# A change to a kernel

A Trainium2 kernel in raw Bass. Each change is traced through the code before it is run; then its result is given, and at the end why.

## The inputs

From the reference program:

~~~python
kernel_name = 'mk_conv_preact_d2_conv_nchw1024_40ef30'
~~~

The reference program's inputs, by name, type and shape:

~~~text
x: float32 [16, 1024, 64, 64]
L0_conv_w_qkv: float32 [768, 1024]
L0_conv_temperature: float32 [8, 1, 1]
L0_conv_w_proj: float32 [1024, 256]
L0_conv_bn_gamma: float32 [1024]
L0_conv_bn_beta: float32 [1024]
L1_conv_w1: float32 [32, 32]
L1_conv_b1: float32 [32]
L1_conv_gn_gamma: float32 [32]
L1_conv_gn_beta: float32 [32]
L1_conv_w_dw: float32 [32, 1, 3, 3]
L1_conv_b_dw: float32 [32]
L1_conv_w_pw: float32 [32, 32]
L1_conv_b_pw: float32 [32]
L1_conv_w_fp: float32 [32, 32]
L1_conv_b_fp: float32 [32]
~~~

## The kernel

This version passes the check below. Parts that the changes do not touch are left out, as marked.

~~~python
import math
from contextlib import ExitStack
import numpy as np
import concourse.bass as bass
from concourse import mybir
F32 = mybir.dt.float32
BF16 = mybir.dt.bfloat16
ALU = mybir.AluOpType
ACT = mybir.ActivationFunctionType
AX = mybir.AxisListType
B, CH, H, W = 16, 1024, 64, 64
PIX = H * W
P = 128
TPB = CH // P
NT = B * TPB
# ... lines 16 to 23 left out
HH = H // 2
def constants():
# ... lines 26 to 42 left out
    c["turn"] = np.einsum("gh,nm->gnmh", np.eye(NG), np.eye(GC)).reshape(P, P)
# ... lines 44 to 84 left out
ARG_ROWS = [0, 1, 3, 2]
PAIRS = HEADS // 2
TURN = P + 9 * NG
FILL_PAIRS = [2, 0, 2, 0, 1, 2]
TURN_FILLS = [(0, 6), (6, 6), (12, 6), (18, 6), (24, 6), (30, 2)]
class Steps:
    def __init__(self, sem, names):
        self.sem, self.names, self.pos = sem, names, 0
    def done(self, name):
        assert self.names[self.pos] == name, (self.names[self.pos], name)
        self.pos = (self.pos + 1) % len(self.names)
        return self.sem
    def at(self, i, name):
        return i * len(self.names) + self.names.index(name) + 1
def begun(i):
    return not isinstance(i, int) or i >= 0
def build(nc, a, out):
# ... lines 102 to 104 left out
    low3 = nc.dram_tensor("low3", [3, 18 * PW, NT, P], BF16, kind="Internal").ap()
    col_sums = nc.dram_tensor("col_sums", [NT, 2, P, W], F32, kind="Internal").ap()
    map_turn = nc.dram_tensor("map_turn", [2, HH, NG, 2, W], F32, kind="Internal").ap()
    with ctx:
# ... lines 109 to 134 left out
        turn = sb("turn", TURN)
# ... lines 136 to 146 left out
        at = [0]
        def carve(cols, dt=F32, parts=P):
            n = cols if dt == F32 else cols // 2
            v = arena[0:parts, at[0]:at[0] + n]
            at[0] += n
            assert at[0] <= ARENA, at[0]
            return v if dt == F32 else v.bitcast(BF16)
# ... lines 154 to 158 left out
        xr = [carve(PIX) for _ in range(XR)]
        wq = carve(TPB * 3 * TD).rearrange("p (t o) -> p t o", t=TPB)
        pooled = [carve(TPB * LOW).rearrange("p (t l) -> p t l", t=TPB) for _ in range(2)]
        st = [carve(2 * TPB) for _ in range(2)]
# ... lines 163 to 168 left out
        vt = [carve(2 * TD).rearrange("p (m d) -> p m d", m=2) for _ in range(2)]
# ... lines 170 to 177 left out
        junk1 = carve(PIX, BF16)
        fours = [carve(PH * W) for _ in range(4)]
        colx = carve(TPB * W).rearrange("p (t w) -> p t w", t=TPB)
        at[0] = mark
# ... lines 182 to 185 left out
        assert at[0] <= mark + XR * PIX
# ... lines 187 to 189 left out
        bmean, bvar = carve(CH), carve(CH)
        ob = [carve(2 * LOW).rearrange("p (o l) -> p o l", o=2) for _ in range(2)]
        ylow = [carve(CH) for _ in range(4)]
        part = [[carve(CH, BF16) for _ in range(3)] for _ in range(4)]
        ones = carve(P)
        zc = [carve(CH) for _ in range(2)]
# ... lines 196 to 202 stand in the diff
        TP = carve(9 * 34 * NG).rearrange("p (t h g) -> p t h g", t=9, g=NG)
        AH = carve(PIX).rearrange("p (n t k) -> p n t k", t=4, k=32)
        MAG = carve(P * KW // 2).rearrange("p (j n k) -> p j n k", j=2, k=KW)
        SQ = [carve(1024).rearrange("p (j r n k) -> p j r n k", j=2, r=2, k=32) for _ in range(2)]
        SQN = carve(P).rearrange("p (j r n) -> p j r n", j=2, r=2)
        FMS = carve(P)
        TS = carve(P)
        SIG = [carve(1024) for _ in range(4)]
        JUNK = carve(PIX, BF16)
# ... lines 212 to 216 left out
        MEAN = carve(2)
# ... lines 218 to 220 left out
        SHW = [carve(P) for _ in range(2)]
        PAR = [carve(32) for _ in range(2)]
# ... lines 223 to 231 left out
        vector_setup = steps("vector_setup", ["eps", "wfp", "zero", "sel", "selw", "max", "rsum", "s1", "p", "wp9", "taps", "c0", "c1", "wts0", "argw", "half0", "half1"])
# ... lines 233 to 244 left out
        vector_imagestats = steps("vector_imagestats", ["mean", "msq", "var0", "rstd", "shift"])
# ... lines 246 to 251 left out
        tensor_head = steps("tensor_head", ["turn", "out"])
        vector_head = steps("vector_head", ["max", "copy"])
        scalar_head = steps("scalar_head", ["exp"])
        tensor_image_end = steps("tensor_image_end", ["turn", "ko", "back", "cov"])
# ... lines 256 to 263 left out
        tensor_bn = steps("tensor_bn", ["z", "mean", "sq"])
        scalar_bn = steps("scalar_bn", ["std0", "std1"])
        vector_ob = steps("vector_ob", ["ob"])
        vector_add = steps("vector_add", ["c0", "c1"])
# ... lines 268 to 276 left out
        vector_front = steps("vector_front", [f"add{q}" for q in range(4)]
                             + ["both", "mean", "msq", "var", "shift", "std", "r64", "offset"] + [f"gx{q}" for q in (0, 3, 1, 2)])
# ... lines 279 to 298 left out
        vector_back = steps("vector_back", ["mean"] + [f"mul{q}" for q in (0, 2, 1, 3)])
        vector_out = steps("vector_out", [f"mean{q}" for q in range(4)])
# ... lines 301 to 308 left out
        def _(sp):
# ... lines 310 to 314 left out
            sp.dma_start(turn[:, 0:P], a["c_turn"]).then_inc(cst, 16)
# ... lines 316 to 334 left out
            with sp.Fori(1, B) as b:
# ... lines 336 to 377 left out
            def load_x(i):
                if begun(i - 1):
                    sp.wait_ge(vector_front.sem, vector_front.at(i - 1, "gx2"))
                sp.dma_start(XS, x_tiles[i]).then_inc(x_landed, 16)
# ... lines 382 to 395 left out
            def store_quarter(i, q):
                sp.wait_ge(vector_out.sem, vector_out.at(i, f"mean{q}"))
                r = ARG_ROWS[q]
                sp.dma_start(out_tiles[i][:, r * 1024:(r + 1) * 1024], SIG[r]).then_inc(stored[r], 16)
            def period(i, u, load=True, new=True):
                if new:
                    load_columns(i + 1)
                if load:
                    load_low(i + 2, u)
                map_out(i, 0)
                if load:
                    load_x(i + 2)
                map_in(i, 0)
                map_out(i, 1)
                map_in(i, 1)
                if begun(i - 1):
                    for q in range(4):
                        store_quarter(i - 1, q)
# ... lines 414 to 417 left out
            period(0, 0)
            period(1, 1)
            with sp.Fori(1, NT // 2 - 1) as pr:
                period(2 * pr, 0)
                period(2 * pr + 1, 1)
            period(NT - 2, 0, load=False)
            period(NT - 1, 1, load=False, new=False)
            for q in range(4):
                store_quarter(NT - 1, q)
            for q in range(4):
                sp.wait_ge(stored[q], 16 * NT)
        @block.gpsimd
        def _(pool):
# ... lines 431 to 447 left out
            with pool.Fori(1, B) as b:
# ... lines 449 to 462 left out
            def front_root(i, u):
                pool.wait_ge(vector_front.sem, vector_front.at(i, "var"))
                pool.tensor_tensor(PAR[u][:, 6:7], PAR[u][:, 4:5], POWER, op=ALU.pow).then_inc(pool_front.done("rstd"), 1)
# ... lines 466 to 468 left out
            def period(i, u, new=True):
                if new:
                    front_root(i + 1, 1 - u)
                gate_root(i)
            front_root(0, 0)
            with pool.Fori(0, NT // 2 - 1) as pr:
                period(2 * pr, 0)
                period(2 * pr + 1, 1)
            period(NT - 2, 0)
            period(NT - 1, 1, new=False)
        @block.scalar
        def _(act):
# ... lines 481 to 505 left out
            def squares_qk(b):
                act.wait_ge(tensor_qkv.sem, tensor_qkv.at(b, "qk"))
                if begun(b - 2):
                    act.wait_ge(tensor_image_end.sem, tensor_image_end.at(b - 2, "turn"))
# ... lines 510 to 520 left out
            def exponentials(b, p):
                k = b * PAIRS + p
                act.wait_ge(vector_head.sem, vector_head.at(k, "max"))
                if begun(k - 1):
                    act.wait_ge(tensor_head.sem, tensor_head.at(k - 1, "turn"))
# ... lines 526 to 570 left out
            with act.Fori(1, B // 2 - 1) as pr:
                image_period(2 * pr, 0)
                image_period(2 * pr + 1, 1)
# ... lines 574 to 607 left out
            def front(i, u, q):
# ... lines 609 to 611 left out
                act.activation(JUNK[:, 1024 * q:1024 * q + 1024], XS[:, 1024 * q:1024 * q + 1024],
                               ACT.Square, accum_out=PAR[u][:, 17 + 2 * q:18 + 2 * q]).then_inc(scalar_front.done(f"sq{q}"), 1)
            def gate_columns(i, u):
                act.wait_ge(tensor_gate.sem, tensor_gate.at(i, "cols"))
                act.activation(SHW[u][:, 64:128], bank[7][:, 128:192], ACT.Tanh, bias=half[:, 0:1],
                               scale=0.5).then_inc(scalar_gate.done("sigc"), 1)
# ... lines 618 to 621 left out
            def gate_stats(i, new):
                act.wait_ge(vector_gate.sem, vector_gate.at(i, "gated"))
                act.wait_ge(scalar_front.sem, scalar_front.at(i + 1 if new else i, "sq3"))
# ... lines 625 to 630 left out
            def turned(i, u, before=None):
                for k, (c0, n) in enumerate(TURN_FILLS):
# ... lines 633 to 638 left out
                    act.activation(TP[:, :, 1 + c0:1 + c0 + n, :].rearrange("p t (a h) g -> p a h t g", h=m),
                                   src[:, :, :, P:TURN].rearrange("p a h (t g) -> p a h t g", g=NG), ACT.Copy).then_inc(scalar_turn.done(f"t{k}"), 1)
                    act.activation(XT[:, :, c0:c0 + n, :].rearrange("p q (a h) e -> p a h q e", h=m),
                                   src[:, :, :, 0:P].rearrange("p a h (q e) -> p a h q e", e=2),
                                   ACT.Copy).then_inc(scalar_turn.done(f"a{k}"), 1)
                    if k == 1:
                        gate_columns(i, u)
# ... lines 646 to 671 left out
            def squares(i, k):
                act.wait_ge(tensor_spectrum.sem, tensor_spectrum.at(i, f"d{k}"))
                if k >= 2:
                    act.wait_ge(vector_spectrum.sem, vector_spectrum.at(i, f"d{k - 2}"))
                elif begun(i - 1):
                    act.wait_ge(vector_spectrum.sem, vector_spectrum.at(i - 1, f"d{k + 2}"))
                act.activation(SQ[k % 2].rearrange("p j r n k -> p (j r n k)"), pair[k % 3][:, :],
                               ACT.Square).then_inc(scalar_spectrum.done(f"d{k}"), 1)
# ... lines 680 to 694 left out
            def sigmoid(i, q):
                act.wait_ge(tensor_back.sem, tensor_back.at(i, f"arg{q}"))
                r = ARG_ROWS[q]
                if begun(i - 1):
                    act.wait_ge(stored[r], 16 * (i))
                rows = SIG[r].rearrange("p (h w) -> p h w", w=W)
                act.activation(rows if r < 2 else rows[:, ::-1, :], pair[1 + q % 2][:, :].rearrange("p (h w) -> p h w", w=W),
                               ACT.Tanh, bias=half[:, 1:2], scale=0.5).then_inc(scalar_back.done(f"sig{q}"), 1)
            def period(i, u, new=True):
                back = begun(i - 1)
                rows_done(i, 0)
                gate_softmax(i)
                if new:
                    front(i + 1, 1 - u, 0)
                rows_done(i, 1)
                if new:
                    front(i + 1, 1 - u, 1)
                rows_done(i, 2)
                rows_done(i, 3)
                if new:
                    front(i + 1, 1 - u, 2)
                    front(i + 1, 1 - u, 3)
                gate_rows(i, u)
                if back:
                    sigmoid(i - 1, 0)
                    sigmoid(i - 1, 1)
                squares(i, 0)
                if back:
                    sigmoid(i - 1, 2)
                    sigmoid(i - 1, 3)
                nyquist(i)
                squares(i, 1)
                gate_stats(i, new)
                for k in range(2, 4):
                    squares(i, k)
                if new:
                    turned(i + 1, 1 - u, i)
                else:
                    root(i, 0)
                    root(i, 1)
                    group_sums(i)
                    frequencies(i)
                    frequency_map(i)
# ... lines 738 to 740 left out
            period(0, 0)
            period(1, 1)
            with act.Fori(1, NT // 2 - 1) as pr:
                period(2 * pr, 0)
                period(2 * pr + 1, 1)
            period(NT - 2, 0)
            period(NT - 1, 1, new=False)
            for q in range(4):
                sigmoid(NT - 1, q)
        @block.vector
        def _(dve):
# ... lines 752 to 754 left out
            dve.tensor_reduce(cw[:, 32:33], cw[:, 0:32], axis=AX.X, op=ALU.add).then_inc(vector_setup.done("wfp"), 1)
# ... lines 756 to 762 left out
            dve.tensor_reduce(cw[:, 33:34], beta_row[:, :], axis=AX.X, op=ALU.max,
# ... lines 764 to 773 left out
            dve.tensor_tensor(turn[:, P:TURN].rearrange("p (t g) -> p t g", g=NG),
                              cw[:, 52:61].unsqueeze(2).to_broadcast([P, 9, NG]),
                              gsel[:, :].unsqueeze(1).to_broadcast([P, 9, NG]), op=ALU.mult).then_inc(vector_setup.done("taps"), 1)
            dve.tensor_tensor(cw[:, 36:37], cw[:, 35:36], colw[:, BPW:BPW + 1], op=ALU.mult).then_inc(vector_setup.done("c0"), 1)
            dve.wait_ge(vector_setup.sem, vector_setup.at(0, "c0"))
# ... lines 779 to 785 left out
            def pool1(b, s, u):
# ... lines 787 to 791 left out
                dve.tensor_reduce(pooled[u][:, s, :], fours[s % 4].rearrange("p (l e) -> p l e", e=4),
                                  axis=AX.X, op=ALU.add).then_inc(vector_pool.done("pool"), 1)
                if s == 0 and begun(b - 1):
                    dve.wait_ge(cx_stored, 16 * b)
                dve.tensor_reduce(colx[:, s, :], fours[s % 4].rearrange("p (r w) -> p w r", r=PH),
                                  axis=AX.X, op=ALU.add).then_inc(vector_pool.done("cols"), 1)
                dve.wait_ge(vector_pool.sem, vector_pool.at(n, "cols"))
                dve.tensor_reduce(st[u][:, s:s + 1], colx[:, s, :], axis=AX.X, op=ALU.add).then_inc(vector_pool.done("sum"), 1)
            def image_variance(b):
                dve.wait_ge(tensor_imagestats.sem, tensor_imagestats.at(b, "stats"))
                n = 1.0 / (GC * PIX)
                dve.tensor_scalar(gn[:, 0:8], bank[6][:, 32:40], n, None, ALU.mult).then_inc(vector_imagestats.done("mean"), 1)
                dve.wait_ge(vector_imagestats.sem, vector_imagestats.at(b, "mean"))
# ... lines 805 to 838 left out
            def head_max(b, p):
                dve.wait_ge(tensor_scores.sem, tensor_scores.at(b * PAIRS + p, "scores"))
                dve.tensor_reduce(hmax, pair[2][:, :].rearrange("p (k m) -> p k m", k=4), axis=AX.X,
                                  op=ALU.max, negate=True).then_inc(vector_head.done("max"), 1)
            def head_copy(b, p):
                k = b * PAIRS + p
                dve.wait_ge(tensor_head.sem, tensor_head.at(k, "turn"))
# ... lines 846 to 856 left out
            def end_scale(b):
                dve.wait_ge(tensor_image_end.sem, tensor_image_end.at(b, "turn"))
# ... lines 859 to 863 left out
            def end_turned(b):
                dve.wait_ge(tensor_image_end.sem, tensor_image_end.at(b, "ko"))
                dve.tensor_copy(ko, bank[7][:, :].rearrange("p (l d) -> p l d", l=2)).then_inc(vector_image_end.done("ko"), 1)
                dve.wait_ge(tensor_image_end.sem, tensor_image_end.at(b, "back"))
# ... lines 868 to 876 left out
            def osum_part(k):
                o, (b0, b1) = k % 2, ((0, 7), (7, 14), (14, 16))[k // 2]
                dve.tensor_reduce(osum[:, o, b0 * PW:b1 * PW].rearrange("p (b w) -> p b w", w=PW),
                                  oall[:, o, b0:b1, :].rearrange("p b (h w) -> p b w h", h=PH),
                                  axis=AX.X, op=ALU.add).then_inc(vector_bn.done(f"osum{k}"), 1)
# ... lines 882 to 941 left out
            with dve.Fori(1, B // 2 - 1) as pr:
                image_period(2 * pr, 0)
                image_period(2 * pr + 1, 1)
# ... lines 945 to 959 left out
            dve.tensor_reduce(omean, osum, axis=AX.X, op=ALU.add).then_inc(vector_bn.done("omean0"), 1)
# ... lines 961 to 972 left out
            dve.wait_ge(tensor_bn.sem, tensor_bn.at(0, "mean"))
            for c in range(2):
                dve.tensor_copy(bmean[:, c * 512:c * 512 + 512], bank[4 + c][:, :]).then_inc(vector_bn.done(f"mean{c}"), 1)
# ... lines 976 to 979 left out
            for c in range(2):
                s = slice(c * 512, c * 512 + 512)
                dve.scalar_tensor_tensor(bvar[:, s], bank[6 + c][:, :], 1.0 / (B * PIX), ylow[0][:, s], op0=ALU.mult,
# ... lines 983 to 1036 left out
            def natural_rows(t, q):
                rows = t.rearrange("p (h s w) -> p h s w", h=HH, s=2)
                if q < 2:
                    return rows[:, 16 * q:16 * q + 16, 0, :]
                top = 63 - 16 * q
                return rows[:, top::-1, 1, :] if top == 15 else rows[:, top:top - 16:-1, 1, :]
            def add_low(i, u, q):
# ... lines 1044 to 1047 left out
                dve.scalar_tensor_tensor(XS[:, s], XS[:, s], 1.0, pair[0][:, :], op0=ALU.mult, op1=ALU.add,
                                         accum_out=PAR[u][:, 16 + 2 * q:17 + 2 * q]).then_inc(vector_front.done(f"add{q}"), 1)
            def variance(i, u):
                par = PAR[u]
                dve.wait_ge(tensor_front.sem, tensor_front.at(i, "stats"))
                if begun(i - 2):
                    dve.wait_ge(vector_back.sem, vector_back.at(i - 2, "mean"))
                n = 1.0 / (GC * PIX)
                dve.tensor_reduce(par[:, 10:12], bank[7][:, 0:8].rearrange("p (q k) -> p k q", k=2), axis=AX.X,
                                  op=ALU.add).then_inc(vector_front.done("both"), 1)
                dve.wait_ge(vector_front.sem, vector_front.at(i, "both"))
                dve.tensor_scalar(par[:, 2:3], par[:, 10:11], n, None, ALU.mult).then_inc(vector_front.done("mean"), 1)
                dve.wait_ge(vector_front.sem, vector_front.at(i, "mean"))
                dve.tensor_scalar(par[:, 3:4], par[:, 2:3], par[:, 2:3], -EPS, ALU.mult, ALU.add).then_inc(vector_front.done("msq"), 1)
                dve.wait_ge(vector_front.sem, vector_front.at(i, "msq"))
                dve.scalar_tensor_tensor(par[:, 4:5], par[:, 11:12], n, par[:, 3:4], op0=ALU.mult,
                                         op1=ALU.subtract).then_inc(vector_front.done("var"), 1)
            def normalise(i, u):
                par = PAR[u]
                dve.wait_ge(pool_front.sem, pool_front.at(i, "rstd"))
                if begun(i - 2):
                    dve.wait_ge(vector_back.sem, vector_back.at(i - 2, "mean"))
                dve.scalar_tensor_tensor(par[:, 7:8], par[:, 2:3], -1.0, par[:, 6:7], op0=ALU.mult,
                                         op1=ALU.mult).then_inc(vector_front.done("shift"), 1)
                dve.tensor_tensor(par[:, 5:6], par[:, 4:5], par[:, 6:7], op=ALU.mult).then_inc(vector_front.done("std"), 1)
# ... lines 1073 to 1090 stand in the diff
                dve.tensor_reduce(EDGE[:, 2::-2], grid[:, 0:2, :], axis=AX.X, op=ALU.add).then_inc(vector_gate.done("edges0"), 1)
                dve.tensor_reduce(EDGE[:, 5:2:-2], grid[:, :, 0:64:63].rearrange("p h w -> p w h"), axis=AX.X,
                                  op=ALU.add).then_inc(vector_gate.done("edges1"), 1)
                dve.tensor_reduce(SM[:, 20:21], par[:, 16:24:2], axis=AX.X, op=ALU.add).then_inc(vector_gate.done("tot"), 1)
                dve.wait_ge(vector_gate.sem, vector_gate.at(i, "tot"))
                dve.scalar_tensor_tensor(SM[:, 21:22], par[:, 2:3], -float(PIX), SM[:, 20:21], op0=ALU.mult,
                                         op1=ALU.add).then_inc(vector_gate.done("tot0"), 1)
                dve.wait_ge(vector_gate.sem, vector_gate.at(i, "tot0"))
                dve.tensor_tensor(SM[:, 22:23], SM[:, 21:22], par[:, 6:7], op=ALU.mult).then_inc(vector_gate.done("tot1"), 1)
                fq = FR[:, 0:9].rearrange("p (a b) -> p a b", a=3)
                dve.tensor_tensor(fq, EDGE[:, 0:3].unsqueeze(2).to_broadcast([P, 3, 3]),
                                  EDGE[:, 3:6].unsqueeze(1).to_broadcast([P, 3, 3]), op=ALU.add).then_inc(vector_gate.done("f0"), 1)
                dve.wait_ge(vector_gate.sem, vector_gate.at(i, "f0"))
                dve.tensor_scalar(FR[:, 0:9], FR[:, 0:9], -1.0, SM[:, 22:23], ALU.mult, ALU.add).then_inc(vector_gate.done("f1"), 1)
                dve.wait_ge(vector_gate.sem, vector_gate.at(i, "f1"))
                corner = fq[:, ::2, ::2]
                dve.scalar_tensor_tensor(corner, grid[:, 1::-1, ::-63], 1.0, corner, op0=ALU.mult,
                                         op1=ALU.add).then_inc(vector_gate.done("corner"), 1)
                dve.wait_ge(vector_gate.sem, vector_gate.at(i, "corner"))
                dve.tensor_tensor(FR[:, 16:25], FR[:, 0:9], wdw[:, :], op=ALU.mult).then_inc(vector_gate.done("fw"), 1)
                dve.wait_ge(vector_gate.sem, vector_gate.at(i, "fw"))
                dve.tensor_reduce(SM[:, 7:8], FR[:, 16:25], axis=AX.X, op=ALU.add).then_inc(vector_gate.done("dw"), 1)
                dve.wait_ge(vector_gate.sem, vector_gate.at(i, "dw"))
                dve.tensor_scalar(SM[:, 8:9], SM[:, 7:8], 1.0 / PIX, colw[:, BDW:BDW + 1], ALU.mult,
                                  ALU.add).then_inc(vector_gate.done("dwb"), 1)
            def column_sums(i, u):
                par = PAR[u]
# ... lines 1118 to 1120 left out
                dve.wait_ge(vector_front.sem, vector_front.at(i, "offset"))
                if begun(i - 1):
                    dve.wait_ge(tensor_gate.sem, tensor_gate.at(i - 1, "cols"))
                dve.tensor_scalar(CS, RC, par[:, 8:9], par[:, 7:8], ALU.mult, ALU.add).then_inc(vector_gate.done("cols"), 1)
            def logits(i):
                dve.wait_ge(tensor_gate.sem, tensor_gate.at(i, "pw"))
# ... lines 1127 to 1140 stand in the diff
            def largest(i):
                dve.wait_ge(tensor_gate.sem, tensor_gate.at(i, "lrow"))
                dve.tensor_reduce(SM[:, 10:11], bank[7][:, 320:352], axis=AX.X, op=ALU.max,
                                  negate=True).then_inc(vector_gate.done("max"), 1)
            def row_sums(i):
                dve.wait_ge(tensor_gate.sem, tensor_gate.at(i, "rows"))
# ... lines 1147 to 1160 left out
            def gate_small(i):
                dve.wait_ge(vector_gate.sem, vector_gate.at(i, "gated"))
                dve.tensor_scalar(SM[:, 2:3], SM[:, 0:1], 1.0 / PIX, None, ALU.mult).then_inc(vector_gate.done("gmean"), 1)
                dve.wait_ge(vector_gate.sem, vector_gate.at(i, "gmean"))
                dve.tensor_scalar(SM[:, 3:4], SM[:, 2:3], SM[:, 2:3], -EPS, ALU.mult, ALU.add).then_inc(vector_gate.done("gmsq"), 1)
            def gate_variance(i):
                dve.wait_ge(vector_gate.sem, vector_gate.at(i, "gmsq"))
                dve.wait_ge(scalar_gate.sem, scalar_gate.at(i, "sq"))
                dve.scalar_tensor_tensor(SM[:, 4:5], SM[:, 1:2], 1.0 / PIX, SM[:, 3:4], op0=ALU.mult,
# ... lines 1170 to 1185 left out
            def squares(i, k):
                dve.wait_ge(scalar_spectrum.sem, scalar_spectrum.at(i, f"d{k}"))
                dve.tensor_tensor(MAG[:, :, 8 * k:8 * k + 8, 0:32], SQ[k % 2][:, :, 0], SQ[k % 2][:, :, 1],
                                  op=ALU.add).then_inc(vector_spectrum.done(f"d{k}"), 1)
            def frequency_sum(i, s):
# ... lines 1191 to 1193 left out
                dst = FMS[:, 0:64].rearrange("p (j n) -> p j n", j=2)
                dve.tensor_reduce(dst[:, :, 16 * s:16 * s + 16], MAG[:, :, 16 * s:16 * s + 16, :], axis=AX.X,
                                  op=ALU.add).then_inc(vector_spectrum.done(f"sum{s}"), 1)
            def weight_map(i):
                dve.wait_ge(tensor_back.sem, tensor_back.at(i, "wmap"))
                if begun(i - 1):
# ... lines 1200 to 1260 stand in the diff
                    add_mean(i - 1, 1 - u, 0)
                    add_mean(i - 1, 1 - u, 1)
                if new:
                    logits(i + 1)
                if back:
                    add_mean(i - 1, 1 - u, 2)
                    add_mean(i - 1, 1 - u, 3)
            for q in range(4):
# ... lines 1269 to 1288 stand in the diff
        def _(pe):
            mm = pe.matmul
            pe.wait_ge(cst, 16 * N_CONST)
            pe.wait_ge(upl, 16 * 1)
            pe.wait_ge(blocks, 16 * (3 * NG))
            pe.wait_ge(vector_setup.sem, vector_setup.at(0, "selw"))
            mm(bank[0][:, 128:256], argw_t[:, :], ident[:, :], start=True, stop=True).then_inc(tensor_setup.done("argw"), 1)
            pe.wait_ge(vector_setup.sem, vector_setup.at(0, "s1"))
            mm(bank[0][:, 0:1], wpbd[:, :], cw[:, 35:36], start=True, stop=True).then_inc(tensor_setup.done("p"), 1)
            pe.wait_ge(vector_setup.sem, vector_setup.at(0, "c1"))
            mm(bank[0][:, 1:2], gones[:, :], cw[:, 43:44], start=True, stop=True).then_inc(tensor_setup.done("const"), 1)
            pe.wait_ge(vector_setup.sem, vector_setup.at(0, "argw"))
            def image_stats(b, u):
# ... lines 1302 to 1305 left out
                mm(bank[6][:, 32:48], gones[:, :], st[u], start=True, stop=True).then_inc(tensor_imagestats.done("stats"), 1)
            def project_qk(b, u, first, last):
# ... lines 1308 to 1311 left out
                for n in range(first, last):
                    o, t = divmod(n, TPB)
                    ins = mm(pair[0][:, o * LOW:(o + 1) * LOW], wq[:, t, o * P:(o + 1) * P],
# ... lines 1315 to 1317 left out
            def project_v(b, u, first, last):
                if first == 0 and begun(b - 1):
                    pe.wait_ge(vector_qkv.sem, vector_qkv.at(b - 1, "v"))
                for n in range(first, last):
                    m, t = divmod(n, TPB)
                    ins = mm(bank[2][:, m * TD:(m + 1) * TD], pooled[u][:, t, m * P:(m + 1) * P],
# ... lines 1324 to 1326 left out
            def squared_lengths(b):
# ... lines 1328 to 1330 left out
                for o in range(4):
                    for c in range(2):
                        k = 4 * (2 * o + c)
                        ins = mm(bank[6][:, k:k + 4], qk2[:, o, c * P:(c + 1) * P], gsel[:, :], start=True, stop=True)
                ins.then_inc(tensor_norm.done("norm"), 1)
            def spread_lengths(b):
                pe.wait_ge(scalar_qkv.sem, scalar_qkv.at(b, "wide"))
                for o in range(4):
                    for c in range(2):
                        ins = mm(pair[2][:, o * LOW + c * P:o * LOW + (c + 1) * P], qk2[:, o, c * P:(c + 1) * P], ident[:, :],
                                 start=True, stop=True)
                ins.then_inc(tensor_norm.done("expand"), 1)
            def head_scores(b, p):
# ... lines 1344 to 1347 left out
                for l in range(2):
                    for j in range(2):
                        h = 2 * p + j
                        lo, o = 32 * (h % 4), h // 4
                        ins = mm(pair[2][:, j * 512 + l * LOW:j * 512 + (l + 1) * LOW], qk[lo:lo + 32, o, l * P:(l + 1) * P],
                                 qk[lo:lo + 32, 2 + o, :], start=True, stop=True)
                ins.then_inc(tensor_scores.done("scores"), 1)
            def head_turn(b, p, more=False, last=False):
# ... lines 1356 to 1370 left out
                ins.then_inc(tensor_head.done("turn"), 1)
            def head_out(b, p, u):
# ... lines 1373 to 1378 left out
                for m in range(2):
                    for j in range(2):
                        h = 2 * p + j
                        lo, o = 32 * (h % 4), h // 4
                        ins = mm(bank[3][lo:lo + 32, o * LOW:(o + 1) * LOW], vt[u][:, m, DPH * h:DPH * h + DPH], probT[:, j, m, :],
                                 start=(m == 0), stop=(m == 1))
                ins.then_inc(tensor_head.done("out"), 1)
            def end_turn(b):
# ... lines 1387 to 1391 left out
                ins.then_inc(tensor_image_end.done("turn"), 1)
            def end_gram(b):
                pe.wait_ge(vector_image_end.sem, vector_image_end.at(b, "oT"))
                pe.wait_ge(vector_head.sem, vector_head.at(b * PAIRS + PAIRS - 1, "copy"))
                for l in range(2):
                    for k in range(2):
                        ins = mm(bank[7][:, l * TD:(l + 1) * TD], gram[:, k, l * P:(l + 1) * P], oT[:, k, :],
# ... lines 1399 to 1404 left out
                ins.then_inc(tensor_image_end.done("back"), 1)
            def end_covariance(b):
                pe.wait_ge(vector_image_end.sem, vector_image_end.at(b, "ko"))
                for o in range(2):
                    for k in range(2):
                        ins = mm(bank[3][:, o * TD:(o + 1) * TD], oT[:, k, o * P:(o + 1) * P], ko[:, k, :],
# ... lines 1411 to 1457 left out
            with pe.Fori(1, B // 2 - 1) as pr:
                image_period(2 * pr, 0)
                image_period(2 * pr + 1, 1)
# ... lines 1461 to 1468 left out
            for o in range(2):
                for c in range(2):
                    for k in range(2):
                        ins = mm(bank[2 * o + c][:, :], cov[:, k, o * P:(o + 1) * P], wp[:, k, c * 512:(c + 1) * 512],
# ... lines 1473 to 1475 left out
            for c in range(2):
                for o in range(2):
                    ins = mm(bank[4 + c][:, :], ones, wm[:, o, c * 512:(c + 1) * 512], start=(o == 0), stop=(o == 1))
            ins.then_inc(tensor_bn.done("mean"), 1)
            pe.wait_ge(vector_bn.sem, vector_bn.at(0, "zw3"))
            for c in range(2):
                for o in range(2):
                    ins = mm(bank[6 + c][:, :], ones, zw[:, o, c * 512:(c + 1) * 512], start=(o == 0), stop=(o == 1))
            ins.then_inc(tensor_bn.done("sq"), 1)
            for s in range(2):
                for c in range(2):
# ... lines 1487 to 1490 left out
                    for o in range(2):
                        ins = mm(bank[4 + 2 * s + c][:, :], osum[:, o, s * P:(s + 1) * P], wp[:, o, c * 512:(c + 1) * 512],
                                 start=(o == 0), stop=(o == 1))
            ins.then_inc(tensor_sums.done("z"), 1)
            def low_columns(k):
# ... lines 1496 to 1499 left out
                mm(bank[4 + k % 4][:, :], zc[s][:, t * P:(t + 1) * P], wide, start=True, stop=True).then_inc(tensor_columns.done("wide"), 1)
            def low(n):
# ... lines 1502 to 1505 left out
                for c in range(2):
                    for o in range(2):
                        ins = mm(bank[2 * k + c][:, :], ob[b % 2][:, o, k * P:(k + 1) * P], wp[:, o, c * 512:(c + 1) * 512],
# ... lines 1509 to 1519 left out
            def up(i, u, q):
                if q > 0:
                    pe.wait_ge(vector_front.sem, vector_front.at(i, f"add{q - 1}"))
                for e in range(2):
                    k = 4 * q + 2 * e
                    mm(bank[e][:, 0:128], YS[u][:, k, :], upmat[:, 128:256], start=True, stop=True)
                    mm(bank[e][:, 128:384], YS[u][:, k + 1, :], upmat[:, :], start=True, stop=True)
                    ins = mm(bank[e][:, 384:512], YS[u][:, k + 2, :], upmat[:, 0:128], start=True, stop=True)
                ins.then_inc(tensor_front.done(f"up{q}"), 1)
            def stats(i, u):
                pe.wait_ge(vector_front.sem, vector_front.at(i, "add3"))
                if begun(i - 1):
# ... lines 1532 to 1538 stand in the diff
                        pe.wait_ge(scalar_spectrum.sem, scalar_spectrum.at(i - 1, "d2"))
                elif k == 1:
                    if begun(i - 1):
                        pe.wait_ge(scalar_spectrum.sem, scalar_spectrum.at(i - 1, "d3"))
                elif k == 4:
                    if begun(i - 1):
                        pe.wait_ge(scalar_spectrum.sem, scalar_spectrum.at(i - 1, "gsum"))
                else:
                    pe.wait_ge(vector_front.sem, vector_front.at(i, "gx2"))
                    pe.wait_ge(scalar_turn.sem, scalar_turn.at(i, f"a{2 if k == 5 else k - 2}"))
# ... lines 1549 to 1555 stand in the diff
                mm(bank[7][:, 128:192], w1bd[:, :], CS, start=True, stop=True).then_inc(tensor_gate.done("cols"), 1)
            def pointwise(i):
                pe.wait_ge(vector_gate.sem, vector_gate.at(i, "dwb"))
                pe.wait_ge(scalar_gate.sem, scalar_gate.at(i, "sigc"))
                mm(bank[7][:, 64:65], wptbd[:, :], SM[:, 8:9], start=True, stop=True).then_inc(tensor_gate.done("pw"), 1)
            def logits(i):
                pe.wait_ge(vector_gate.sem, vector_gate.at(i, "lsel"))
                mm(bank[7][:, 320:352], gones[:, :], FRL, start=True, stop=True).then_inc(tensor_gate.done("lrow"), 1)
            def row_sums(i):
                pe.wait_ge(scalar_spectrum.sem, scalar_spectrum.at(i, "b3"))
                pe.wait_ge(scalar_gate.sem, scalar_gate.at(i, "exprow"))
                for t in (E_COS, O_COS):
                    for g in range(NG):
                        ins = mm(bank[7][32 * g:32 * g + 32, 256:320], AH[:, :, t, 0], rsel[:, (2 * g + t) * 64:(2 * g + t + 1) * 64],
                                 start=(t == E_COS), stop=(t == O_COS))
                ins.then_inc(tensor_gate.done("rows"), 1)
            def row_gate(i):
                pe.wait_ge(vector_gate.sem, vector_gate.at(i, "rows"))
                mm(bank[7][:, 384:448], w1bd[:, :], RS, start=True, stop=True).then_inc(tensor_gate.done("w1"), 1)
            def constant(i):
                pe.wait_ge(vector_gate.sem, vector_gate.at(i, "kc"))
                mm(bank[6][:, 384:385], grows[:, :], SM[:, 18:19], start=True, stop=True).then_inc(tensor_gate.done("const"), 1)
            def row_transform(i, k):
# ... lines 1579 to 1582 left out
                for c in range(8):
                    n = 8 * k + c
                    data = XT[:, 2 * n:2 * n + 2].rearrange("p j h e -> p (j h e)")
                    ins = mm(bank[2 + 2 * (k % 2) + c // 4][:, (c % 4) * P:(c % 4 + 1) * P], data,
# ... lines 1587 to 1590 left out
            def nyquist(i):
                pe.wait_ge(scalar_spectrum.sem, scalar_spectrum.at(i, "d0"))
                for part, w, t in ((0, NSIN, O_SIN), (1, COS, E_SIN)):
                    for j in range(2):
                        s = slice(64 * j, 64 * j + 64)
                        ins = mm(bank[j][:, 32 * part:32 * part + 32], dft_col[s, w], AH[s, :, t, 31],
                                 start=True, stop=True)
                ins.then_inc(tensor_spectrum.done("nyq"), 1)
            def column_transform(i, k, new=True):
                if k == 0:
                    pe.wait_ge(scalar_spectrum.sem, scalar_spectrum.at(i, "b3"))
                    if new:
# ... lines 1603 to 1608 left out
                for part, w, t, low_ in ((0, COS, E_COS, 0), (0, NSIN, O_SIN, 1), (1, SIN, O_COS, 0), (1, COS, E_SIN, 1)):
                    for j in range(2):
                        s = slice(64 * j, 64 * j + 64)
                        dst = bank[2 * (k % 3) + j][:, 256 * part:256 * part + 256].rearrange("p (n k) -> p n k", k=32)
                        ins = mm(dst[:, :, low_:32], dft_col[s, w], AH[s, 8 * k:8 * k + 8, t, 0:32 - low_],
                                 start=(low_ == 0), stop=(low_ == 1))
                ins.then_inc(tensor_spectrum.done(f"d{k}"), 1)
            def group_sum(i):
                pe.wait_ge(vector_gate.sem, vector_gate.at(i, "alg"))
                pe.wait_ge(vector_map.sem, vector_map.at(i, "wmap"))
                grid = GT.rearrange("c (h p w) -> c h p w", h=HH, p=2)
                for p in range(2):
                    for j in range(4):
                        ins = mm(bank[2 + p][32 * j:32 * j + 32, :], ALG, grid[:, 8 * j:8 * j + 8, p, :], start=True, stop=True)
                ins.then_inc(tensor_back.done("gsum"), 1)
            def weight_map(i):
                pe.wait_ge(scalar_spectrum.sem, scalar_spectrum.at(i, "d1"))
                for tap in range(9):
                    kh, kw_ = divmod(tap, 3)
                    for p in range(2):
                        d = kh - 1 if p == 0 else 1 - kh
                        s = slice(64 * p, 64 * p + 64)
                        ins = mm(bank[2 + p][:, 0:W], TP[s, tap, 1 + d:33 + d, :].rearrange("p h g -> p (h g)"),
                                 shifts[s, W * kw_:W * kw_ + W], start=(tap == 0), stop=(tap == 8))
                ins.then_inc(tensor_back.done("wmap"), 1)
            def frequency_turn(i):
                pe.wait_ge(vector_spectrum.sem, vector_spectrum.at(i, "sum1"))
                mm(bank[6][:, 128:256], FMS, natural[:, :], start=True, stop=True).then_inc(tensor_spectrum.done("t"), 1)
            def frequency_map(i):
                pe.wait_ge(scalar_spectrum.sem, scalar_spectrum.at(i, "fm"))
                for p in range(2):
                    for c in range(2):
                        ins = mm(bank[6][:, 256 + 64 * p:320 + 64 * p], resize[:, (2 * p + c) * P:(2 * p + c + 1) * P],
                                 TS[:, 64 * c:64 * c + 64], start=(c == 0), stop=(c == 1))
                ins.then_inc(tensor_back.done("fmap"), 1)
            def arguments(i, p, last=False):
# ... lines 1645 to 1648 left out
                else:
                    pe.wait_ge(scalar_back.sem, scalar_back.at(i, "sig1"))
                for e in range(2):
                    for k in range(2):
                        j = 2 * k + e
                        s = slice(32 * j, 32 * j + 32)
# ... lines 1655 to 1661 stand in the diff
                for k in range(4):
                    row_transform(i, k)
                    if new:
                        up(i + 1, 1 - u, k)
                row_sums(i)
                if back:
                    arguments(i - 1, 0)
                row_gate(i)
                column_transform(i, 0, new)
                if new:
                    stats(i + 1, 1 - u)
                if back:
                    arguments(i - 1, 1)
                nyquist(i)
                for k in range(1, 4):
# ... lines 1677 to 1696 stand in the diff
            pe.wait_ge(YL[0], 16 * 6)
            for k in range(4):
                up(0, 0, k)
            stats(0, 0)
            for k in range(2):
                turn_fill(0, 0, k)
            column_gate(0)
            for k in range(2, 5):
                turn_fill(0, 0, k)
# ... lines 1706 to 1718 stand in the diff
    g = {k: np.ascontiguousarray(v) for k, v in inputs.items()}
    def col(v):
        return np.tile(v.reshape(GC, -1), (NG, 1))
    return {
        "x": g["x"],
# ... lines 1724 to 1746 left out
~~~

## The check

Each version is built for the chip and then run in the instruction-level simulator with its race detector on. The run must end, and the outputs must be finite and agree with the reference within bounds. A version can fail by a data race, a semaphore race, a deadlock, NaN or inf, wrong values, a read of memory that it has not written, or a refusal by the build. The simulator fills memory that was never written with NaN and refuses most reads of bytes that still belong to an earlier tile.

## Change 1, to the kernel above

~~~diff
--- before.py
+++ after.py
@@ -196,7 +196,7 @@
         colu = [carve(8 * W) for _ in range(4)]
         at[0] = 0
         XS = carve(PIX)
-        X = [carve(PIX) for _ in range(2)]
+        X = [carve(PIX) for _ in range(3)]
         YS = [carve(17 * P, BF16, 96).rearrange("p (i c) -> p i c", i=17) for _ in range(2)]
         GT = carve(PIX)
         XT = carve(PIX).rearrange("p (q h e) -> p q h e", q=64, e=2)
@@ -1073,18 +1073,18 @@
                 dve.wait_ge(vector_front.sem, vector_front.at(i, "std"))
                 dve.tensor_scalar(par[:, 8:9], par[:, 6:7], 1.0 / 64, None, ALU.mult).then_inc(vector_front.done("r64"), 1)
                 dve.tensor_scalar(par[:, 9:10], par[:, 5:6], 2.0, 1.0, ALU.mult, ALU.add).then_inc(vector_front.done("offset"), 1)
-            def normalise_quarters(i, u, quarters):
+            def normalise_quarters(i, u, x, quarters):
                 par = PAR[u]
                 dve.wait_ge(vector_front.sem, vector_front.at(i, "shift"))
                 for q in quarters:
-                    if begun(i - 2):
-                        dve.wait_ge(vector_back.sem, vector_back.at(i - 2, f"mul{ARG_ROWS.index(q)}"))
-                    dve.tensor_scalar(natural_rows(X[u], q), XS[:, q * 1024:q * 1024 + 1024].rearrange("p (h w) -> p h w", w=64),
+                    if begun(i - 3):
+                        dve.wait_ge(vector_back.sem, vector_back.at(i - 3, f"mul{ARG_ROWS.index(q)}"))
+                    dve.tensor_scalar(natural_rows(X[x], q), XS[:, q * 1024:q * 1024 + 1024].rearrange("p (h w) -> p h w", w=64),
                                       par[:, 6:7], par[:, 7:8], ALU.mult, ALU.add).then_inc(vector_front.done(f"gx{q}"), 1)
             ggrid = GT.rearrange("p (h w) -> p h w", h=64)
-            def filter_mean(i, u):
+            def filter_mean(i, u, x):
                 par = PAR[u]
-                grid = X[u].rearrange("p (h w) -> p h w", h=64)
+                grid = X[x].rearrange("p (h w) -> p h w", h=64)
                 dve.wait_ge(vector_front.sem, vector_front.at(i, "gx2"))
                 if begun(i - 1):
                     dve.wait_ge(scalar_gate.sem, scalar_gate.at(i - 1, "expcol"))
@@ -1127,14 +1127,14 @@
                 dve.tensor_tensor(SM[:, 9:10], bank[7][:, 64:65], colw[:, BPW:BPW + 1], op=ALU.add).then_inc(vector_gate.done("x2m"), 1)
                 dve.wait_ge(vector_gate.sem, vector_gate.at(i, "x2m"))
                 dve.tensor_scalar(FRL, csel[:, :], SM[:, 9:10], None, ALU.mult).then_inc(vector_gate.done("lsel"), 1)
-            def gate_columns(i, u, q):
+            def gate_columns(i, u, x, q):
                 if q == 0:
                     dve.wait_ge(scalar_gate.sem, scalar_gate.at(i, "sigc"))
                     dve.tensor_scalar(SHW[u][:, 64:128], SHW[u][:, 64:128], 0.5, 0.5, ALU.mult, ALU.add).then_inc(vector_gate.done("gatec"), 1)
                     dve.wait_ge(vector_gate.sem, vector_gate.at(i, "gatec"))
                     if begun(i - 1):
                         dve.wait_ge(tensor_back.sem, tensor_back.at(i - 1, "gsum"))
-                grid = X[u].rearrange("p (h w) -> p h w", h=64)
+                grid = X[x].rearrange("p (h w) -> p h w", h=64)
                 s = slice(16 * q, 16 * q + 16)
                 dve.tensor_tensor(ggrid[:, s], grid[:, s], SHW[u][:, 64:128].unsqueeze(1).to_broadcast([P, 16, 64]),
                                   op=ALU.mult).then_inc(vector_gate.done(f"t1{q}"), 1)
@@ -1200,61 +1200,64 @@
                     dve.wait_ge(map_stored, 16 * (2 * i))
                 dve.tensor_copy(MAP[:, 0].rearrange("p (s w) -> p s w", s=2),
                                 pair[1][:, :].rearrange("p (s w) -> p s w", s=2)[:, :, 0:W]).then_inc(vector_map.done("wmap"), 1)
-            def multiply(i, u, q):
-                if q == 0:
-                    if begun(i - 1):
-                        dve.wait_ge(vector_out.sem, vector_out.at(i - 1, "mean3"))
-                    dve.tensor_copy(MEAN, PAR[u][:, 2:10:7]).then_inc(vector_back.done("mean"), 1)
+            def keep_mean(i, u):
+                if begun(i - 1):
+                    dve.wait_ge(vector_out.sem, vector_out.at(i - 1, "mean3"))
+                dve.tensor_copy(MEAN, PAR[u][:, 2:10:7]).then_inc(vector_back.done("mean"), 1)
+            def multiply(i, u, x, q):
                 dve.wait_ge(vector_back.sem, vector_back.at(i, "mean"))
                 dve.wait_ge(scalar_back.sem, scalar_back.at(i, f"sig{q}"))
                 r = ARG_ROWS[q]
                 dve.scalar_tensor_tensor(SIG[r].rearrange("p (h w) -> p h w", w=64),
-                                         SIG[r].rearrange("p (h w) -> p h w", w=64), MEAN[:, 1:2], natural_rows(X[u], r),
+                                         SIG[r].rearrange("p (h w) -> p h w", w=64), MEAN[:, 1:2], natural_rows(X[x], r),
                                          op0=ALU.add, op1=ALU.mult).then_inc(vector_back.done(f"mul{q}"), 1)
             def add_mean(i, u, q):
                 dve.wait_ge(vector_back.sem, vector_back.at(i, f"mul{q}"))
                 r = ARG_ROWS[q]
                 dve.tensor_scalar(SIG[r], SIG[r], 0.5, MEAN[:, 0:1], ALU.mult,
                                   ALU.add).then_inc(vector_out.done(f"mean{q}"), 1)
-            def period(i, u, new=True):
+            def period(i, u, x, new=True):
                 back = begun(i - 1)
+                nxt, prv = (x + 1) % 3, (x + 2) % 3
                 largest(i)
                 for q in range(4):
                     if new:
                         add_low(i + 1, 1 - u, q)
                     if q == 3:
                         row_sums(i)
-                    gate_columns(i, u, q)
+                    gate_columns(i, u, x, q)
                 softmax_weight(i)
                 gate_rows(i, u)
                 if back:
-                    multiply(i - 1, 1 - u, 0)
-                    multiply(i - 1, 1 - u, 2)
+                    keep_mean(i - 1, 1 - u)
                 if new:
                     variance(i + 1, 1 - u)
+                if back:
+                    multiply(i - 1, 1 - u, prv, 0)
+                if new:
+                    normalise(i + 1, 1 - u)
+                    normalise_quarters(i + 1, 1 - u, nxt, (0, 3))
                 squares(i, 0)
-                if new:
-                    normalise(i + 1, 1 - u)
-                    normalise_quarters(i + 1, 1 - u, (0, 3))
-                squares(i, 1)
                 gate_small(i)
                 gate_variance(i)
-                if back:
-                    multiply(i - 1, 1 - u, 1)
+                squares(i, 1)
                 weights(i)
                 weight_map(i)
                 if new:
                     column_sums(i + 1, 1 - u)
                 if back:
-                    multiply(i - 1, 1 - u, 3)
+                    multiply(i - 1, 1 - u, prv, 2)
+                if new:
+                    normalise_quarters(i + 1, 1 - u, nxt, (1, 2))
                 constant(i)
-                if new:
-                    normalise_quarters(i + 1, 1 - u, (1, 2))
                 nyquist(i)
                 squares(i, 2)
                 squares(i, 3)
-                if new:
-                    filter_mean(i + 1, 1 - u)
+                if back:
+                    multiply(i - 1, 1 - u, prv, 1)
+                    multiply(i - 1, 1 - u, prv, 3)
+                if new:
+                    filter_mean(i + 1, 1 - u, nxt)
                 frequency_sum(i, 0)
                 frequency_sum(i, 1)
                 if back:
@@ -1269,20 +1272,21 @@
                 add_low(0, 0, q)
             variance(0, 0)
             normalise(0, 0)
-            normalise_quarters(0, 0, (0, 3))
-            normalise_quarters(0, 0, (1, 2))
+            normalise_quarters(0, 0, 0, (0, 3))
+            normalise_quarters(0, 0, 0, (1, 2))
             column_sums(0, 0)
-            filter_mean(0, 0)
+            filter_mean(0, 0, 0)
             logits(0)
-            period(0, 0)
-            period(1, 1)
-            with dve.Fori(1, NT // 2 - 1) as pr:
-                period(2 * pr, 0)
-                period(2 * pr + 1, 1)
-            period(NT - 2, 0)
-            period(NT - 1, 1, new=False)
+            period(0, 0, 0)
+            period(1, 1, 1)
+            with dve.Fori(0, (NT - 8) // 6) as pr:
+                for k in range(2, 8):
+                    period(6 * pr + k, k % 2, k % 3)
+            for i in range(NT - 6, NT):
+                period(i, i % 2, i % 3, new=i + 1 < NT)
+            keep_mean(NT - 1, 1)
             for q in (0, 2, 1, 3):
-                multiply(NT - 1, 1, q)
+                multiply(NT - 1, 1, (NT - 1) % 3, q)
             for q in range(4):
                 add_mean(NT - 1, 1, q)
         @block.tensor
@@ -1532,7 +1536,7 @@
                     pe.wait_ge(scalar_gate.sem, scalar_gate.at(i - 1, "sigr"))
                 pe.wait_ge(scalar_front.sem, scalar_front.at(i, "sq3"))
                 mm(bank[7][:, 0:8], gones[:, :], PAR[u][:, 16:24], start=True, stop=True).then_inc(tensor_front.done("stats"), 1)
-            def turn_fill(i, u, k):
+            def turn_fill(i, x, k):
                 if k == 0:
                     pe.wait_ge(vector_front.sem, vector_front.at(i, "gx3"))
                     if begun(i - 1):
@@ -1549,7 +1553,7 @@
                 c0, n = TURN_FILLS[k]
                 for c in range(n):
                     at_ = bank[2 * FILL_PAIRS[k] + c // 3][:, TURN * (c % 3):TURN * (c % 3 + 1)]
-                    ins = mm(at_, X[u][:, (c0 + c) * P:(c0 + c + 1) * P], turn[:, :], start=True, stop=True)
+                    ins = mm(at_, X[x][:, (c0 + c) * P:(c0 + c + 1) * P], turn[:, :], start=True, stop=True)
                 ins.then_inc(tensor_turn.done(f"a{k}"), 1)
             def column_gate(i):
                 pe.wait_ge(vector_gate.sem, vector_gate.at(i, "cols"))
@@ -1655,7 +1659,7 @@
                         ins = mm(bank[2 + 2 * k + e][:, :], argw[s, :], ROWS[s, p, :], start=True, stop=True)
                         if e == 1:
                             ins.then_inc(tensor_back.done(f"arg{2 * p + k}"), 1)
-            def period(i, u, n, new=True):
+            def period(i, u, x, n, new=True):
                 back = begun(i - 1)
                 if new:
                     pe.wait_ge(YL[1 - u], 16 * (6 * (n + 1)))
@@ -1677,20 +1681,20 @@
                     column_transform(i, k)
                 weight_map(i)
                 if new:
-                    turn_fill(i + 1, 1 - u, 0)
-                    turn_fill(i + 1, 1 - u, 1)
+                    turn_fill(i + 1, (x + 1) % 3, 0)
+                    turn_fill(i + 1, (x + 1) % 3, 1)
                 constant(i)
                 if new:
                     column_gate(i + 1)
                 group_sum(i)
                 if new:
-                    turn_fill(i + 1, 1 - u, 2)
-                    turn_fill(i + 1, 1 - u, 3)
-                    turn_fill(i + 1, 1 - u, 4)
+                    turn_fill(i + 1, (x + 1) % 3, 2)
+                    turn_fill(i + 1, (x + 1) % 3, 3)
+                    turn_fill(i + 1, (x + 1) % 3, 4)
                     pointwise(i + 1)
                 frequency_turn(i)
                 if new:
-                    turn_fill(i + 1, 1 - u, 5)
+                    turn_fill(i + 1, (x + 1) % 3, 5)
                 frequency_map(i)
                 if new:
                     logits(i + 1)
@@ -1706,13 +1710,13 @@
             pointwise(0)
             turn_fill(0, 0, 5)
             logits(0)
-            period(0, 0, 0)
-            period(1, 1, 1)
-            with pe.Fori(1, NT // 2 - 1) as pr:
-                period(2 * pr, 0, pr)
-                period(2 * pr + 1, 1, pr + 1)
-            period(NT - 2, 0, NT // 2 - 1)
-            period(NT - 1, 1, 0, new=False)
+            period(0, 0, 0, 0)
+            period(1, 1, 1, 1)
+            with pe.Fori(0, (NT - 8) // 6) as pr:
+                for k in range(2, 8):
+                    period(6 * pr + k, k % 2, k % 3, 3 * pr + (k + 1) // 2)
+            for i in range(NT - 6, NT):
+                period(i, i % 2, i % 3, (i + 1) // 2, new=i + 1 < NT)
             for p in range(2):
                 arguments(NT - 1, p, last=True)
 def laid_out(inputs):
~~~

### Trace

1. The hunks, in order.
- `X` goes from 2 to 3 slots of `PIX` fp32, and every later carve moves by 4096 columns.
- `normalise_quarters` and `filter_mean` gain `x`; the reuse wait goes from tile i-2 to i-3.
- `gate_columns` takes `X[x]`.
- The `MEAN` copy leaves `multiply` and becomes `keep_mean`. The vector period is reordered.
- The vector prologue, loop and tail change: the loop steps six tiles.
- `turn_fill` takes `x` in place of `u`.
- The PE period gains `x`, and its prologue, loop and tail change likewise.

2. Loop cover. NT = 16*8 = 128, so (128-8)//6 = 20 trips.
- Trip 0 runs tiles 2..7, trip 10 runs 62..67, trip 19 runs 116..121. The tail `range(NT - 6, NT)` runs 122..127, and periods 0 and 1 stand in front, so every tile runs once.
- Since 6*pr is a multiple of 2 and of 3, `k % 2` and `k % 3` are i%2 and i%3. Tile 121 uses X slot 1 and tile 122 slot 2.
- ACT, SP and Pool keep two-tile loops, but waits use absolute counts from `at(i, name)`, so trip shapes need not match.

3. PE's `n`. Old: period 2pr had n = pr and period 2pr+1 had pr+1, which is (i+1)//2. New: `3 * pr + (k + 1) // 2`. For i=2 that is 1, for i=3 it is 2, for i=7 it is 4, for i=121 (pr 19, k 7) it is 61. The tail gives 61 at 122 and 63 at 126, the old NT//2-1. The YL thresholds are unchanged.

4. Does each X reader find its own tile? In period i, `nxt` is (i+1)%3 and `prv` is (i+2)%3 = (i-1)%3. At i=2: x=2, nxt=0, prv=1. `normalise_quarters(3)` writes slot 0, `turn_fill(3)` reads slot (2+1)%3 = 0, and period 3 is called with x=0. The final `multiply` uses 127%3 = 1, the slot tile 127 was written to. All agree.

5. Can the write to slot 0 for tile 3 hit a reader of tile 0? The write waits for `vector_back.at(0, mul..)`, with `ARG_ROWS.index(q)` naming the matching quarter. `multiply(0,...)` ran in period 1 and waited for `sig{q}` of tile 0, which waited for PE's `arg{q}` of tile 0, issued after `turn_fill(0, ...)` on PE. The Trainium skill's tensor-engine page states that matmuls complete in program order, so those reads have ended. Tile 0's `gate_columns` and `filter_mean` reads are earlier on Vector, and `group_sum` reads GT, not X. Closed by the i-3 wait; for tiles 0..2 the slot is fresh and `begun` skips the wait.

6. Does `keep_mean` still protect MEAN and PAR? In period i it waits for `mean3` of tile i-2, the last `add_mean` of period i-1. It reads columns 2 and 9 of PAR[1-u]. Next, `variance(i+1, 1-u)` writes columns 10, 11, 2, 3, 4 and first waits for `vector_back.at(i-1, "mean")`, exactly that copy. Column 9 is rewritten in `normalise`, which has the same wait. `add_low` writes only columns 16 and up beforehand. Each `multiply` waits for "mean". For tile 127 `keep_mean(NT - 1, 1)` stands before the four multiplies.

7. Do the `done` assertions hold?
- `vector_back`: mean, mul0, mul2, mul1, mul3. The new order is the same.
- `vector_front`: add0-3, both..var, shift..offset, gx0, gx3, gx1, gx2. `normalise` precedes the quarters; same.
- `vector_gate`: gate_small, gate_variance, weights, `column_sums` and `filter_mean` keep their relative order. The bodies of weights and constant are left out.
- `vector_spectrum`: squares 0, 1, nyquist, 2, 3 in the old order. `vector_out` is unchanged.

8. Is there a cycle from the new order? ACT runs sig0, sig1, squares 0, sig2, sig3, nyquist, squares 1, `gate_stats`, squares 2, 3.
- Vector `multiply(i-1, 0)` now follows `variance`, which needs PE `stats(i+1)`, issued after `column_transform(i, 0)`. None of these needs a later Vector step.
- `gate_variance` now precedes squares 1 on Vector. It needs ACT's "sq", issued after ACT's squares 1, which needs only Vector d3 of tile i-1. ACT squares 2 needs d0, already issued.
- `multiply(i-1, 2)` needs sig2, which follows squares 0 on ACT.
- gx1 and gx2 now precede `constant`. They need only mul of tile i-2, so Vector's `constant` is only later, not locked.
- mul1 and mul3 follow Vector squares 3, whose ACT source needs d1, issued on Vector before it. sig1 and sig3 are already through by then.
- SP: `load_x(i + 2)` waits for gx2(i+1) and stands before `store_quarter(i - 1)`, which waits for means at the end of Vector's period i. Vector needs no store of i-1 before then; ACT's sigmoid for that SIG row runs in period i+1.
No cycle appears.

9. Do removed delays expose a shared buffer? XS is loaded for i+2 only after gx2(i+1), which closes Vector's reads; the ACT squares of XS closed before `variance` through `stats`, which waits for sq3. SIG is updated in place by `multiply` after `sig{q}`, and `add_mean` waits for `mul{q}`. PSUM banks 2..5 of the arguments are read by ACT's sigmoids, whose place is untouched. Part of the waits in `column_transform` and `arguments` is left out.

10. Operands: `X` slices keep shape and dtype, and no engine or memory kind changes. Both SBUF inputs of each `scalar_tensor_tensor` start at partition 0.

11. Space. The growth is 16 KiB per partition. The printed last-phase carves come to about 4096 + 12288 + 2176 + 8192 + 1224 + 4096 + about 2100 + 2048 + 384 + 4096 + 2048 and some small ones, roughly 43 to 45 thousand fp32 columns, below the 53248 that 208 KiB holds. `ARENA`, `XR` and the constants' sizes are left out, so `assert at[0] <= ARENA` cannot be settled; nothing printed exceeds a limit.

12. Does the shift bring new overlays? Buffers after X move 4096 columns, so YS, GT or TP overlie other bytes of the earlier phases. YS now starts at 16384, possibly over `colu`. The handover waits into the last phase are in left-out lines. Nothing printed shows an unordered access.

13. Weighing: the slot rotation, counts and waits all close. The riskiest new access is the write of tile i+1 into the slot of tile i-2, closed by `vector_back.at(i - 3, f"mul{ARG_ROWS.index(q)}")`. What remains is the arena bound and the shifted overlay, neither showing a fault in the printed lines. The forecast is a pass, with the build's space check and a handover race as the residual risks.

Verdict before the run: it passes the check (chance of passing: 75 in 100).

### Result

The version passed the check. It also gave the right result on a Trainium2 chip.

## Why change 1 passed

A near version deadlocked:

~~~text
DeadlockException: Deadlock detected!
simulate(): machine quiescent with 12 timeline(s) still parked — deadlock:
  Core 0: DVE waits for an instruction of its own.
  The program has branches, so an instruction said to be still to come may never run.
  Core 0: DVE is stuck at I-4286 (TensorReduce, kernel.py:1056): vector_back (Sem174) is 0 and must be >= 1. DVE I-4293 (TensorCopy, kernel.py:1207) would add 1, but comes 4 instructions after this wait, on the same engine; 69 more instructions would add to it.
[cut]
~~~

From that version to this one:

~~~diff
--- before.py
+++ after.py
@@ -1201,9 +1201,9 @@
                 dve.tensor_copy(MAP[:, 0].rearrange("p (s w) -> p s w", s=2),
                                 pair[1][:, :].rearrange("p (s w) -> p s w", s=2)[:, :, 0:W]).then_inc(vector_map.done("wmap"), 1)
+            def keep_mean(i, u):
+                if begun(i - 1):
+                    dve.wait_ge(vector_out.sem, vector_out.at(i - 1, "mean3"))
+                dve.tensor_copy(MEAN, PAR[u][:, 2:10:7]).then_inc(vector_back.done("mean"), 1)
             def multiply(i, u, x, q):
-                if q == 0:
-                    if begun(i - 1):
-                        dve.wait_ge(vector_out.sem, vector_out.at(i - 1, "mean3"))
-                    dve.tensor_copy(MEAN, PAR[u][:, 2:10:7]).then_inc(vector_back.done("mean"), 1)
                 dve.wait_ge(vector_back.sem, vector_back.at(i, "mean"))
                 dve.wait_ge(scalar_back.sem, scalar_back.at(i, f"sig{q}"))
@@ -1229,4 +1229,6 @@
                 softmax_weight(i)
                 gate_rows(i, u)
+                if back:
+                    keep_mean(i - 1, 1 - u)
                 if new:
                     variance(i + 1, 1 - u)
@@ -1283,4 +1285,5 @@
             for i in range(NT - 6, NT):
                 period(i, i % 2, i % 3, new=i + 1 < NT)
+            keep_mean(NT - 1, 1)
             for q in (0, 2, 1, 3):
                 multiply(NT - 1, 1, (NT - 1) % 3, q)
~~~

The change splits Vector's period so that `multiply(i - 1, ..., 0)` follows `variance(i + 1, 1 - u)`. `variance` waits for `vector_back.at(i - 2, "mean")`, counted in its own tile, because it rewrites `PAR` column 2, which the `MEAN` copy still reads. In period i that copy is for tile i-1. The place that could break is therefore Vector waiting for an increment that Vector issues later.

The near version kept the copy inside `multiply` under `if q == 0`, behind `variance`. The first trip with a wait is period 1: `variance(2, 0)` needs `vector_back.at(0, "mean")` = 0*5+1 = 1. The message says the same: a `TensorReduce` (the "both" reduce) finds `vector_back` at 0 and needs 1, while a `TensorCopy` 4 instructions later on the same engine would add it. Those four are "mean", "msq", "var" and the copy.

Here `keep_mean(i - 1, 1 - u)` stands before `variance`. Its own wait, `mean3` of tile i-2, is met by `add_mean` in period i-1. `keep_mean(NT - 1, 1)` supplies the last tile. Before the change, `multiply(i - 1, 1 - u, 0)`, with the copy, stood ahead of `variance`.

The rule, that an engine cannot pass a wait which only its own later instruction meets, comes from the message and the code's order.

The trace in hindsight. Step 6 decided it: the copy comes first, "Next, `variance(i+1, 1-u)`", which waits for "exactly that copy". It treated the wait as protection of `PAR`; step 8, the cycle check, did not list it among what `variance` needs.

Step 8 has two false steps. "needs only Vector d3 of tile i-1": ACT `squares(i, 1)` also waits for `tensor_spectrum.at(i, "d1")`. "They need only mul of tile i-2": `normalise_quarters` also waits for `vector_front` "shift". Neither makes a cycle.

The recounted numbers of the other steps hold. Steps 7, 8, 9, 11 and 12 rested partly on left-out lines; "possibly over `colu`" was a guess. The result settles the arena bound and the overlay doubt.

To carry over. When a reordering moves work past a wait on the same engine's own semaphore, work out the awaited count for the first trip and check that the instruction which adds it is issued earlier on that engine.
